# Re-timing of the recurrence and expert-FFN overlap: step positions on TensorE and ScalarE, and the order of layernorm work on VectorE and GpSimd

A Trainium2 kernel in raw Bass, reviewed for correctness before it was run.

## The reference

~~~python
import numpy as np
import jax
import jax.numpy as jnp
def _softmax(x, axis=-1):
    return jax.nn.softmax(x, axis=axis)
def _gelu(x):
    return jax.nn.gelu(x, approximate=True)
def _silu(x):
    return jax.nn.silu(x)
def _sigmoid(x):
    return jax.nn.sigmoid(x)
def _layernorm(x, axis=-1, eps=1e-05):
    m = jnp.mean(x, axis=axis, keepdims=True)
    v = jnp.var(x, axis=axis, keepdims=True)
    return (x - m) / jnp.sqrt(v + eps)
def _scatter_add(tgt, idx, src, axis=0):
    return tgt.at[idx].add(src)
def _segment_sum(src, seg, n):
    return jax.ops.segment_sum(src, seg, n)
kernel_name = 'mk_hybrid_d1_jaxref_r8_7ec2b7'
def setup_inputs(seed: int=0):
    np.random.seed(seed)
    _w = jnp.asarray
    def _L0_attn_a_setup():
        import jax, jax.numpy as jnp
        import numpy as np
        N_SCALES = 11
        D4 = [0.4829629131445341, 0.8365163037378079, 0.2241438680420134, -0.1294095225512604]
        B, N, D, H = (4, 256, 128, 16)
        HD = D // H
        def _shift(t, offset):
            return jnp.pad(t, ((0, 0), (0, 0), (offset, 0), (0, 0)))[:, :, :t.shape[2], :]
        key = jax.random.key(seed)
        ks = jax.random.split(key, 10)
        s = 0.02
        return {'x': jax.random.normal(ks[0], (B, N, D), jnp.float32), 'W_qkv': jax.random.normal(ks[1], (3 * D, D), jnp.float32) * s, 'b_qkv': jnp.zeros((3 * D,), jnp.float32), 'W_out': jax.random.normal(ks[2], (D, D), jnp.float32) * s, 'b_out': jnp.zeros((D,), jnp.float32), 'W_gate': jax.random.normal(ks[3], (D, D), jnp.float32) * s, 'b_gate': jnp.full((D,), 2.0, jnp.float32), 'scale_gain': jnp.zeros((N_SCALES, H), jnp.float32), 'W_qscale': jax.random.normal(ks[4], (N_SCALES, HD), jnp.float32) * 0.01, 'identity_bypass': jnp.full((H,), -4.0, jnp.float32)}
    _L0_attn_a_in = _L0_attn_a_setup()
    def _L0_attn_b_setup():
        import jax, jax.numpy as jnp
        import numpy as np
        LN_EPS = 1e-05
        key = jax.random.key(seed)
        ks = jax.random.split(key, 4)
        B_, S, D = (32, 128, 128)
        return {'x': jax.random.normal(ks[0], (B_, S, D), dtype=jnp.float32), 'A': jax.random.normal(ks[1], (D, D), dtype=jnp.float32) * 0.01, 'B': jax.random.normal(ks[2], (D, D), dtype=jnp.float32) * 0.01, 'C': jax.random.normal(ks[3], (D, D), dtype=jnp.float32) * 0.01, 'gamma': jnp.ones((D,), dtype=jnp.float32), 'beta': jnp.zeros((D,), dtype=jnp.float32)}
    _L0_attn_b_in = _L0_attn_b_setup()
    def _L0_ffn_setup():
        import jax, jax.numpy as jnp
        import numpy as np
        DIM, HIDDEN, E = (128, 512, 8)
        B, L = (2, 256)
        key = jax.random.key(seed)
        ks = jax.random.split(key, 6)
        s_in = 1.0 / np.sqrt(DIM)
        s_h = 1.0 / np.sqrt(HIDDEN)
        return {'x': jax.random.normal(ks[0], (B, L, DIM), dtype=jnp.float32), 'Wg': jax.random.uniform(ks[1], (E, DIM), jnp.float32, -s_in, s_in), 'W1': jax.random.uniform(ks[2], (E, DIM, HIDDEN), jnp.float32, -s_in, s_in), 'b1': jax.random.uniform(ks[3], (E, HIDDEN), jnp.float32, -s_in, s_in), 'W2': jax.random.uniform(ks[4], (E, HIDDEN, DIM), jnp.float32, -s_h, s_h), 'b2': jax.random.uniform(ks[5], (E, DIM), jnp.float32, -s_h, s_h)}
    _L0_ffn_in = _L0_ffn_setup()
    _d = {'L0_attn_a_x': _L0_attn_a_in['x'], 'L0_attn_a_W_qkv': _L0_attn_a_in['W_qkv'], 'L0_attn_a_b_qkv': _L0_attn_a_in['b_qkv'], 'L0_attn_a_W_out': _L0_attn_a_in['W_out'], 'L0_attn_a_b_out': _L0_attn_a_in['b_out'], 'L0_attn_a_W_gate': _L0_attn_a_in['W_gate'], 'L0_attn_a_b_gate': _L0_attn_a_in['b_gate'], 'L0_attn_a_scale_gain': _L0_attn_a_in['scale_gain'], 'L0_attn_a_W_qscale': _L0_attn_a_in['W_qscale'], 'L0_attn_a_identity_bypass': _L0_attn_a_in['identity_bypass'], 'L0_attn_b_A': _L0_attn_b_in['A'], 'L0_attn_b_B': _L0_attn_b_in['B'], 'L0_attn_b_C': _L0_attn_b_in['C'], 'L0_attn_b_gamma': _L0_attn_b_in['gamma'], 'L0_attn_b_beta': _L0_attn_b_in['beta'], 'L0_ffn_Wg': _L0_ffn_in['Wg'], 'L0_ffn_W1': _L0_ffn_in['W1'], 'L0_ffn_b1': _L0_ffn_in['b1'], 'L0_ffn_W2': _L0_ffn_in['W2'], 'L0_ffn_b2': _L0_ffn_in['b2']}
    _x0 = _d['L0_attn_a_x']
    _d['L0_attn_a_x'] = jax.random.normal(jax.random.fold_in(jax.random.key(seed), 1), (16, 512, 128), dtype=_x0.dtype)
    del _x0
    return _d
def reference(L0_attn_a_x, L0_attn_a_W_qkv, L0_attn_a_b_qkv, L0_attn_a_W_out, L0_attn_a_b_out, L0_attn_a_W_gate, L0_attn_a_b_gate, L0_attn_a_scale_gain, L0_attn_a_W_qscale, L0_attn_a_identity_bypass, L0_attn_b_A, L0_attn_b_B, L0_attn_b_C, L0_attn_b_gamma, L0_attn_b_beta, L0_ffn_Wg, L0_ffn_W1, L0_ffn_b1, L0_ffn_W2, L0_ffn_b2):
    def _L0_attn_a_ref(x, W_qkv, b_qkv, W_out, b_out, W_gate, b_gate, scale_gain, W_qscale, identity_bypass):
        import jax, jax.numpy as jnp
        import numpy as np
        N_SCALES = 11
        D4 = [0.4829629131445341, 0.8365163037378079, 0.2241438680420134, -0.1294095225512604]
        B, N, D, H = (4, 256, 128, 16)
        HD = D // H
        def _shift(t, offset):
            return jnp.pad(t, ((0, 0), (0, 0), (offset, 0), (0, 0)))[:, :, :t.shape[2], :]
        Bx, Nx, Dx = x.shape
        qkv = x @ W_qkv.T + b_qkv
        q, k, v = jnp.split(qkv, 3, axis=-1)
        q = q.reshape(Bx, Nx, H, HD).transpose(0, 2, 1, 3)
        k = k.reshape(Bx, Nx, H, HD).transpose(0, 2, 1, 3)
        v = v.reshape(Bx, Nx, H, HD).transpose(0, 2, 1, 3)
        q_offset = jnp.einsum('bhnd,sd->bhns', q, W_qscale)
        prior = scale_gain.T[None, :, None, :]
        gains = jax.nn.softmax(q_offset + prior, axis=-1)
        out = jnp.zeros_like(q)
        for j in range(N_SCALES):
            d = 1 << j
            g_j = gains[:, :, :, j:j + 1]
            for tau, h_coef in enumerate(D4):
                offset = d * tau
                if offset >= Nx:
                    continue
                k_s = k if offset == 0 else _shift(k, offset)
                v_s = v if offset == 0 else _shift(v, offset)
                qk = jnp.sum(q * k_s, axis=-1, keepdims=True)
                out = out + g_j * h_coef * qk * v_s
        bypass = jax.nn.softplus(identity_bypass)[None, :, None, None]
        local_qk = jnp.sum(q * k, axis=-1, keepdims=True)
        out = out + bypass * local_qk * v
        gathered = out.transpose(0, 2, 1, 3).reshape(Bx, Nx, Dx)
        gate = jax.nn.sigmoid(x @ W_gate.T + b_gate)
        return gathered * gate @ W_out.T + b_out
    def _L0_attn_b_ref(x, A, B, C, gamma, beta):
        import jax, jax.numpy as jnp
        import numpy as np
        LN_EPS = 1e-05
        batch, seq_len, d = x.shape
        xb = jnp.einsum('bsd,ed->sbe', x, B)
        def step(h, xb_t):
            h = jnp.tanh(h @ A.T + xb_t)
            y = h @ C.T
            return (h, y)
        h0 = jnp.zeros((batch, d), dtype=x.dtype)
        _, ys = jax.lax.scan(step, h0, xb)
        out = jnp.transpose(ys, (1, 0, 2)) + x
        mu = jnp.mean(out, axis=-1, keepdims=True)
        var = jnp.mean(jnp.square(out - mu), axis=-1, keepdims=True)
        return (out - mu) * jax.lax.rsqrt(var + LN_EPS) * gamma + beta
    def _L0_ffn_ref(x, Wg, W1, b1, W2, b2):
        import jax, jax.numpy as jnp
        import numpy as np
        DIM, HIDDEN, E = (128, 512, 8)
        B, L = (2, 256)
        gate_logits = jnp.einsum('bld,ed->ble', x, Wg)
        top1 = jnp.argmax(gate_logits, axis=-1)
        out = jnp.zeros_like(x)
        for e in range(E):
            mask = (top1 == e)[..., None]
            h = jax.nn.gelu(jnp.einsum('bld,dh->blh', x, W1[e]) + b1[e], approximate=False)
            y = jnp.einsum('blh,hd->bld', h, W2[e]) + b2[e]
            out = jnp.where(mask, y, out)
        return out
    x = L0_attn_a_x
    x = x + _L0_attn_a_ref(_layernorm(x, axis=-1), L0_attn_a_W_qkv, L0_attn_a_b_qkv, L0_attn_a_W_out, L0_attn_a_b_out, L0_attn_a_W_gate, L0_attn_a_b_gate, L0_attn_a_scale_gain, L0_attn_a_W_qscale, L0_attn_a_identity_bypass)
    x = x + _L0_ffn_ref(_layernorm(x, axis=-1), L0_ffn_Wg, L0_ffn_W1, L0_ffn_b1, L0_ffn_W2, L0_ffn_b2)
    x = x + _L0_attn_b_ref(_layernorm(x, axis=-1), L0_attn_b_A, L0_attn_b_B, L0_attn_b_C, L0_attn_b_gamma, L0_attn_b_beta)
    x = x + _L0_ffn_ref(_layernorm(x, axis=-1), L0_ffn_Wg, L0_ffn_W1, L0_ffn_b1, L0_ffn_W2, L0_ffn_b2)
    return x
_drawn_inputs = setup_inputs
def setup_inputs(seed=0):
    import zlib
    import numpy as np
    out = dict(_drawn_inputs(seed))
    spreads = {'L0_attn_a_b_qkv': (0.0, 0.443),
     'L0_attn_a_b_out': (0.0, 0.1),
     'L0_attn_a_b_gate': (2.0, 0.6),
     'L0_attn_a_scale_gain': (0.0, 0.8),
     'L0_attn_a_identity_bypass': (-4.0, 0.6),
     'L0_attn_b_gamma': (1.0, 0.2),
     'L0_attn_b_beta': (0.0, 0.1)}
    factors = {'L0_attn_a_W_qkv': 3.324,
     'L0_attn_a_W_out': 3.277,
     'L0_attn_a_W_gate': 8.0,
     'L0_attn_a_W_qscale': 8.0,
     'L0_attn_b_A': 8.0,
     'L0_attn_b_B': 4.987,
     'L0_attn_b_C': 5.377}
    for name, (base, spread) in spreads.items():
        noise = np.random.default_rng([zlib.crc32(name.encode()), seed]).standard_normal(out[name].shape)
        drawn = base * np.exp(spread * noise) if base else spread * noise
        out[name] = jnp.asarray(drawn.astype(out[name].dtype))
    for name, factor in factors.items():
        out[name] = (out[name] * factor).astype(out[name].dtype)
    return out
~~~

## The kernel before

This version passed the check below.

Parts that the change does not touch are left out, as marked.

~~~python
from collections import namedtuple
from contextlib import ExitStack
import numpy as np
import concourse.bass as bass
from concourse import mybir
F32 = mybir.dt.float32
F32R = mybir.dt.float32r
I32 = mybir.dt.int32
ACT = mybir.ActivationFunctionType
ALU = mybir.AluOpType
X_AXIS = mybir.AxisListType.X
ds = bass.ds
P = 128
NB, NT, D, H, NS, NE, NH = 16, 512, 128, 16, 11, 8, 512
HD = D // H
TILES = NB * NT // P
TT = P // NB
CT = 32
CW = CT * NB
TPC = CW // P
CHUNKS = NT // CT
Job = namedtuple("Job", "first chunks tiles slots")
# ... lines 23 to 25 left out
PACK = 8
assert NE == 8
JOB = [job(0, 4), job(4, 4), job(8, 4), job(12, 4)] + [job(0, 4), job(4, 4), job(8, 4), job(12, 2), job(14, 2)]
JOBS, PASS1 = len(JOB), 4
CHUNKS_BEFORE = [sum(x.chunks for x in JOB[:n]) for n in range(JOBS + 1)]
TILES_BEFORE = [sum(x.tiles for x in JOB[:n]) for n in range(JOBS + 1)]
SLOTS_BEFORE = [sum(x.slots for x in JOB[:n]) for n in range(JOBS + 1)]
GT, ST = max(x.tiles for x in JOB), max(x.slots for x in JOB)
GC = GT * P // CW
HC = NH // P
RING = 8
EPS = 1e-5
D4 = [0.4829629131445341, 0.8365163037378079, 0.2241438680420134, -0.1294095225512604]
POW = [1 << m for m in range(9)]
TRI = [3 << m for m in range(8)]
PAD = 96 * NB
C_ID, C_UP, C_BLK, C_SEL = 0, 128, 256, 384
C_HM = C_SEL + 64
C_REV = C_HM + H
C_KT = C_REV + NE
C_SI = C_KT + GT
C_PW = C_SI + ST
C_KEPT = C_PW + ST
C_ESEL = C_KEPT
C_ALL = C_ESEL + 8 * P
# ... lines 51 to 66 left out
class Steps:
    def __init__(self, eng, sem):
        self.eng, self.sem, self.base, self.n = eng, sem, 0, 0
    def enter(self, start, i, per):
        self.base, self.n = i * per + start, 0
    def leave(self, total):
        self.base, self.n = 0, total
    def done(self, ins):
        ins.then_inc(self.sem, 1)
        self.n += 1
    def wait(self):
        self.eng.wait_ge(self.sem, self.base + self.n)
def active(i):
    last = CT * (i + 1) - 1
    g0 = [m for m in range(8) if POW[m] <= last]
    g1 = [m for m in range(8) if TRI[m] <= last]
    return g0, g1, POW[8] <= last
def products_of(i):
    g0, g1, g2 = active(i)
    return 1 + len(g0) + len(g1) + int(g2)
def pool_products(i):
    return min(4, len(active(i)[1]) - 1) + int(active(i)[2])
RANGES = [(1, 2), (2, 3), (3, 4), (4, 6), (6, 8), (8, 12), (12, CHUNKS - 1)]
for _lo, _hi in RANGES:
    assert all(active(x) == active(_lo) for x in range(_lo, _hi))
POOL_BEFORE = [sum(pool_products(x) for x in range(i)) for i in range(CHUNKS + 1)]
PRODUCTS_BEFORE = [sum(products_of(x) for x in range(i)) for i in range(CHUNKS + 1)]
def chunk_of(slot, h):
    return None if slot.pair is None else 2 * slot.pair + h
Slot = namedtuple("Slot", "tiles prep gather pair")
SLOTS = [
    Slot(None, 0, None, None),
    Slot(0, 1, None, None),
    Slot(1, 2, None, 0),
    Slot(2, 3, 1, 1),
    Slot(3, 4, 2, 2),
    Slot(4, None, 3, 3),
    Slot(None, 5, 4, 4),
    Slot(5, None, None, 5),
    Slot(None, 6, 5, 6),
    Slot(6, 7, None, 7),
    Slot(7, 8, 6, None),
    Slot(8, None, 7, None),
]
PREP_STEPS = [14 + 4 * q for q in range(GC)]
LEAD = 3
def pieces_after(n, h, k):
    lead = LEAD if h == 0 else 0
    if k < lead:
        return []
    steps, half = CT - lead, JOB[n].slots // 2
    at = range((k - lead) * 5 * half // steps, (k - lead + 1) * 5 * half // steps)
    return [(h * half + p // 5, p % 5) for p in at]
def build(nc, a, consts, out):
    with ExitStack() as ctx:
        def sb(name, shape, dt=F32):
            return ctx.enter_context(nc.sbuf_tensor(name, shape, dt))
        def sem(name):
            return ctx.enter_context(nc.semaphore(name))
        xs = [nc.dram_tensor(f"sorted_x{f}", (ST * P, D), F32, kind="Internal").ap() for f in range(2)]
        ys = [nc.dram_tensor(f"sorted_y{f}", (ST * P, D), F32, kind="Internal").ap() for f in range(2)]
        X = sb("X", [P, TILES * D])
        XN = sb("XN", [P, TILES * D])
        cst = sb("cst", [P, C_KEPT])
        w2 = sb("w2", [P, NE * HC * D])
        b1T = sb("b1T", [P, NE * HC])
        b2bc = sb("b2bc", [P, NE * D])
        wgT = sb("wgT", [P, 32])
        projT = sb("projT", [P, 4 * D])
        outT = sb("outT", [P, D])
        abcT = sb("abcT", [P, 3 * D])
        qkvb = sb("qkvb", [P, 4])
        halfgb = sb("halfgb", [P, 1])
        brow = sb("brow", [P, 3 * D])
        zero = sb("zero", [P, 512])
        ones = sb("ones", [P, P])
        mqs = sb("mqs", [P, H * NS])
        prow = sb("prow", [1, H * NS])
        byp = sb("byp", [P, 6])
        blkw = sb("blkw", [P, P])
        esel = sb("esel", [P, 8 * P], F32R)
        nums = sb("nums", [P, 4])
        raw = sb("raw", [P, TILES * 6])
        mean = sb("mean", [P, TILES])
        rstd = sb("rstd", [P, TILES])
        raw2 = sb("raw2", [P, TPC * 6])
        mean2 = sb("mean2", [P, TPC])
        rstd2 = sb("rstd2", [P, TPC])
        raw3 = sb("raw3", [P, TPC * 6])
        mean3 = sb("mean3", [P, TPC])
# ... lines 157 to 165 left out
        K = sb("K", [P, PAD + NB * NT])
        V = sb("V", [P, PAD + NB * NT])
# ... lines 168 to 173 left out
        NPROD, NTERM = 5, 6
# ... lines 175 to 212 left out
        bank = [ctx.enter_context(nc.psum_tensor(f"bank{j}", [P, 512], F32)) for j in range(8)]
# ... lines 214 to 222 left out
        S = {n: sem(n) for n in names}
# ... lines 224 to 321 left out
        def _(pool):
# ... lines 323 to 348 left out
            MOMENTS = 4
            def statistics_of(r):
                pool.wait_ge(S["stats"], (r + 1) * GC)
                ts = slice(r * GT, (r + 1) * GT)
                moments(raw[:, r * GT * 6:(r + 1) * GT * 6], mean[:, ts], rstd[:, ts], GT).then_inc(S["rstd"], 1)
# ... lines 354 to 367 left out
                    if j > 1:
                        pool.wait_ge(S["terms_added"], adds + (j - 1))
                    nc.gpsimd.tensor_tensor(acc, acc if j > 1 else term[0], term[j % NTERM],
                                            ALU.add).then_inc(S["terms_added"], 1)
            statistics_of(0)
            chunk(0, 0, 1)
            for lo, hi in RANGES:
                if lo < CHUNKS // GC:
                    statistics_of(lo)
                with pool.Fori(lo, hi) as i:
                    chunk(i, lo, i + 1)
            chunk(CHUNKS - 1, CHUNKS - 1, None)
            def scatter(n):
                pool.wait_ge(S["f_xn"], CHUNKS_BEFORE[n + 1])
                pool.wait_ge(S["f_slots_ready"], 2 * n + 1)
                if n < 2:
                    pool.wait_ge(S["zeros_written"], 16 * 2 * ((ST + 3) // 4))
                else:
                    pool.wait_ge(S["f_hidden"], SLOTS_BEFORE[n - 1])
                for t in range(JOB[n].tiles):
                    g = JOB[n].first * TPC + t
                    at = TILES_BEFORE[n] + t
                    nc.gpsimd.indirect_dma_start(
                        out=xs[n % 2], out_offset=bass.IndirectOffsetOnAxis(ap=slot_i[:, at:at + 1], axis=0),
                        in_=XN[:, g * D:(g + 1) * D], in_offset=None).then_inc(S["f_scattered"], 16)
            def gather(n):
                pool.wait_ge(S["f_scattered"], 16 * TILES_BEFORE[n + 1])
                for u in range(2):
                    pool.wait_ge(ys_out[u], 16 * SLOTS_BEFORE[n + 1] // 2)
                for t in range(JOB[n].tiles):
                    g = JOB[n].first * TPC + t
                    at = TILES_BEFORE[n] + t
                    nc.gpsimd.indirect_dma_start(
                        out=XN[:, g * D:(g + 1) * D], out_offset=None, in_=ys[n % 2],
                        in_offset=bass.IndirectOffsetOnAxis(ap=slot_i[:, at:at + 1], axis=0),
                    ).then_inc(S["f_gathered"], 16)
            def moments_in(c):
                pool.wait_ge(S["r_stats"], c + 1)
                moments(raw3[:], mean3[:], rstd3[:], TPC).then_inc(S["r_rstd"], 1)
            def moments_out(c):
                pool.wait_ge(S["r_stats2"], c + 1)
                moments(raw2[:], mean2[:], rstd2[:], TPC).then_inc(S["r_rstd2"], 1)
            def recurrence_moments(c):
                if c is not None:
                    if c > 0:
                        moments_out(c - 1)
                    if c + 1 < CHUNKS:
                        moments_in(c + 1)
            for slot in SLOTS:
                if slot.pair == 0:
                    gather(0)
                    moments_in(0)
                recurrence_moments(chunk_of(slot, 0))
                if slot.prep == JOBS - 1:
                    moments_out(CHUNKS - 1)
                if slot.prep is not None:
                    pool.wait_ge(S["f_stats"], CHUNKS_BEFORE[slot.prep + 1])
                    w = JOB[slot.prep].tiles
                    moments(raw[:, 0:6 * w], mean[:, 0:w], rstd[:, 0:w], w).then_inc(S["f_rstd"], 1)
                if slot.gather is not None:
                    gather(slot.gather)
                recurrence_moments(chunk_of(slot, 1))
                if slot.prep is not None:
                    scatter(slot.prep)
            gather(JOBS - 1)
        @block.scalar
        def _(act):
            def load(dst, src):
                act.dma_start(dst, src).then_inc(S["weights_in"], 16)
            for j in range(3):
                load(wload[:, j * D:(j + 1) * D], a["W_qkv"][j * D:(j + 1) * D, :])
            for j, n in enumerate(["W_gate", "W_out", "A", "B", "C"]):
                load(wload[:, (3 + j) * D:(4 + j) * D], a[n])
            load(small[0:NE, 0:D], a["Wg"])
            load(small[0:32, P:2 * P], a["b1"].rearrange("e (c p) -> (e c) p", p=P))
            with nc.allow_non_contiguous_dma(reason="a few small vectors become columns"):
                load(qkvb[:, 0:3], a["b_qkv"].rearrange("(a p) -> p a", p=P))
                load(qkvb[:, 3:4], a["b_gate"].rearrange("(p a) -> p a", a=1))
                load(byp[:, 0:1], bass.AP(a["identity_bypass"].tensor, 0, [[1, H], [0, HD], [1, 1]]))
                load(srows.rearrange("s (h i) -> s h i", i=HD),
                     bass.AP(a["W_qscale"].tensor, 0, [[HD, NS], [0, H], [1, HD]]))
                load(prow[:].rearrange("a (h s) -> a h s", h=H), bass.AP(a["scale_gain"].tensor, 0, [[0, 1], [1, H], [H, NS]]))
            for j, n in enumerate(["b_out", "gamma", "beta"]):
                act.dma_start(brow[:, j * D:(j + 1) * D], a[n].partition_broadcast(P)).then_inc(S["norm_in"], 16)
            step = Steps(act, S["act_step"])
            act.wait_ge(S["weights_in"], 16 * 15)
            step.done(nc.scalar.activation(byp[:, 1:2], byp[:, 0:1], ACT.Abs))
            step.wait()
            step.done(nc.scalar.activation(byp[:, 2:3], byp[:, 1:2], ACT.Exp, scale=-1.0))
            step.wait()
            nc.scalar.activation(byp[:, 3:4], byp[:, 2:3], ACT.Ln, bias=1.0).then_inc(S["softplus"], 1)
            act.wait_ge(S["setup_done"], 1)
# ... lines 460 to 522 left out
                act.wait_ge(S["f_lT_psum"], CHUNKS_BEFORE[n + 1])
                act.wait_ge(S["f_lg_psum"], n)
                h = 32 * JOB[n].chunks
                nc.scalar.activation(lT[0:h, :], bank[4][0:h, :], ACT.Copy).then_inc(S["f_lT"], 1)
            def turned(n, s):
                u = s % 2
                act.wait_ge(S["f_transposed"], SLOTS_BEFORE[n] + s + 1)
                if SLOTS_BEFORE[n] + s >= 2:
                    act.wait_ge(S["f_hidden"], SLOTS_BEFORE[n] + s - 1)
                nc.scalar.activation(xTb[u], bank[0][:, 0:P], ACT.Copy).then_inc(S["f_turned"], 1)
            def gelu(n, s, half, words):
                u = s % 2
                e = expert(words, s)
                act.wait_ge(S["f_hidden"], SLOTS_BEFORE[n] + s + 1)
                if SLOTS_BEFORE[n] + s >= 2:
                    act.wait_ge(S["f_y_psum"], SLOTS_BEFORE[n] + s - 1)
                for c in (2 * half, 2 * half + 1):
                    last = nc.scalar.activation(hT[u][:, c * P:(c + 1) * P], bank[2 + u][:, c * P:(c + 1) * P],
                                                ACT.Gelu, bias=b1T[:, ds(e * HC + c, 1)])
                if half:
                    last.then_inc(S["f_gelu"], 1)
            def state(c, k):
                act.wait_ge(S["step_psum"], c * CT + k + 1)
                nc.scalar.activation(hid[c % 2][:, k * NB:(k + 1) * NB], bank[6 + c % 2][:, k * NB:(k + 1) * NB],
                                     ACT.Tanh).then_inc(S["h_ready"], 1)
            for slot in SLOTS:
                for h in range(2):
                    c = chunk_of(slot, h)
                    for k in range(CT):
                        if c is not None:
                            state(c, k)
                        if slot.tiles is not None:
                            if h == 0 and k == LEAD:
                                act.wait_ge(S["f_slots_ready"], 2 * slot.tiles + 2)
                                words = packed_experts(act, slot.tiles)
                                turned(slot.tiles, 0)
                            for s, part in pieces_after(slot.tiles, h, k):
                                if part == 1 and s + 1 < JOB[slot.tiles].slots:
                                    turned(slot.tiles, s + 1)
                                if part >= 3:
                                    gelu(slot.tiles, s, part - 3, words)
                        if slot.prep is not None and h == 0:
                            if k in PREP_STEPS[:JOB[slot.prep].chunks]:
                                tokens_out(slot.prep, PREP_STEPS.index(k))
                            if k == CT - 2:
                                logits_out(slot.prep)
        @block.tensor
        def _(pe):
            pe.wait_ge(S["consts_in"], 32)
            pe.wait_ge(S["weights_in"], 16 * 15)
            for j in range(8):
                nc.tensor.transpose(bank[j // 4][:, (j % 4) * P:(j % 4 + 1) * P], wload[:, j * D:(j + 1) * D], ident)
            nc.tensor.transpose(bank[2][:, 0:NE], small[0:NE, 0:D], ident[0:NE, 0:NE])
            nc.tensor.transpose(bank[2][:, 32:64], small[0:32, P:2 * P], ident[0:32, 0:32])
            nc.tensor.transpose(bank[2][:, 64:64 + NS], srows, ident[0:NS, 0:NS]).then_inc(S["wT_psum"], 1)
            pe.wait_ge(S["filled"], 1)
            pe.wait_ge(S["setup_done"], 1)
            pe.wait_ge(S["norm_in"], 16 * 3)
            def tokens(n):
                pe.wait_ge(S["xn_ready"], n + 1)
                for c in range(TPC):
                    last = nc.tensor.transpose(bank[0][:, c * P:(c + 1) * P], xn[0][:, c * D:(c + 1) * D], ident)
                last.then_inc(S["xT_psum"], 1)
            def keys_values(n, j):
                if j == 0:
                    pe.wait_ge(S["xT_ready"], n + 1)
                nc.tensor.matmul(bank[2 + j][:], projT[:, (1 + j) * D:(2 + j) * D], xnT[:],
                                 start=True, stop=True).then_inc(S["kv_psum"], 1)
            def queries(n):
                nc.tensor.matmul(bank[1][:], projT[:, 0:D], xnT[:], start=True, stop=True).then_inc(S["q_psum"], 1)
            def logits(n):
                pe.wait_ge(S["q_ready"], n + 1)
                pe.wait_ge(S["kv_ready"], n * 2 + 2)
                w = H * NS
                for c in range(TPC):
                    dst = bank[2 + c // 2][:, (c % 2) * w:(c % 2 + 1) * w]
                    nc.tensor.matmul(dst, qT[:, c * P:(c + 1) * P], mqs[:], start=True, stop=False)
                    last = nc.tensor.matmul(dst, ones[0:1, :], prow[:], start=False, stop=True)
                last.then_inc(S["logits"], 1)
            def weight_rows(n, first, end):
                pe.wait_ge(S["weights_ready"], n + 1)
                for c in range(first, end):
                    cs = slice(c * P, (c + 1) * P)
                    nc.tensor.transpose(bank[2][:, cs], w01[0][:, cs], ident)
                    nc.tensor.transpose(bank[3][:, cs], w01[1][:, cs], ident)
                    last = nc.tensor.transpose(bank[0][0:H, cs], w8[:, c * H:(c + 1) * H], ident)
                if end == TPC:
                    last.then_inc(S["rows_psum"], 1)
            def output(n):
# ... lines 612 to 618 left out
            def chunk(i, kind, nxt):
# ... lines 620 to 659 left out
                for g, ms in enumerate((g0, g1, [0] if g2 else [])):
                    if ms and g < 2:
                        pe.wait_ge(S[f"a{g}_low"], i + 1)
                    for k, m in enumerate(ms):
# ... lines 664 to 673 left out
                        nc.tensor.matmul(bank[6 + j % 2][:], lhs, al[g][:], start=False, stop=True).then_inc(
                            S["spread_ready"], 1)
                        if nxt is not None and (g, k) == (0, 0):
                            logits(nxt)
                        if later(i) and (g, k) == (0, 2):
                            output(i - 1)
                        if nxt is not None and j >= 9 and j - 9 < TPC:
                            if later(i) and j == 9:
                                pe.wait_ge(S["resid"], i)
                            weight_rows(nxt, j - 9, TPC if j == products_of(kind) - 1 else j - 8)
# ... lines 684 to 749 left out
            def piece(n, s, part, words):
                if part == 0 and s + 1 < JOB[n].slots:
                    turn(n, s + 1)
                if part in (1, 2):
                    hidden(n, s, part - 1)
                if part in (3, 4) and s > 0:
                    result(n, s - 1, part - 3, words)
            def recurrence_columns(c):
                pe.wait_ge(S["r_xn"], c + 1)
                if c > 1:
                    pe.wait_ge(S["r_stats2"], c - 1)
                columns(bank[1], c * CW).then_inc(S["r_xT_psum"], 1)
            def recurrence_inputs(c):
                pe.wait_ge(S["r_xT"], c + 1)
                nc.tensor.matmul(bank[6 + c % 2][:], abcT[:, D:2 * D], xrT, start=True, stop=True,
                                 skip_group_check=True).then_inc(S["r_xb"], 1)
            def recurrence_output(c):
                u = c % 2
                for k in range(TPC):
                    last = nc.tensor.matmul(bank[1][:, k * D:(k + 1) * D], hid[u][:, k * P:(k + 1) * P],
                                            abcT[:, 2 * D:3 * D], start=True, stop=True)
                last.then_inc(S["r_y"], 1)
            def recurrence_step(c, k):
                u = c % 2
                prev = hid[u][:, (k - 1) * NB:k * NB] if k else hid[1 - u][:, CW - NB:CW]
                pe.wait_ge(S["h_ready"], c * CT + k + 1)
                for q in range(4):
                    last = nc.tensor.matmul(bank[6 + u][32 * q:32 * q + 32, k * NB:(k + 1) * NB],
                                            abcT[:, 32 * q:32 * q + 32], prev, start=False, stop=True,
                                            skip_group_check=True)
                last.then_inc(S["step_psum"], 1)
            pe.wait_ge(S["w2_in"], 32)
            for slot in SLOTS:
                if slot.pair == 0:
                    recurrence_columns(0)
                    recurrence_inputs(0)
                for h in range(2):
                    c = chunk_of(slot, h)
                    for k in range(CT):
                        if c is not None:
                            recurrence_step(c, k)
                            if k == 2 and c > 0:
                                if h == 1 and slot.prep is not None:
                                    pe.wait_ge(S["f_lg"], slot.prep + 1)
                                recurrence_output(c - 1)
                            if k == 10 and c + 1 < CHUNKS:
                                recurrence_columns(c + 1)
                            if k == 20 and c + 1 < CHUNKS:
                                recurrence_inputs(c + 1)
                        if slot.tiles is not None:
                            if h == 0 and k == LEAD:
                                pe.wait_ge(S["f_slots_ready"], 2 * slot.tiles + 2)
                                words = packed_experts(pe, slot.tiles)
                                turn(slot.tiles, 0)
                            for s, part in pieces_after(slot.tiles, h, k):
                                piece(slot.tiles, s, part, words)
                        if slot.prep is not None and h == 0:
                            if k == PREP_STEPS[0] and c is not None:
                                pe.wait_ge(S["r_xT"], c + 2)
                            if k == PREP_STEPS[0] and slot.prep == JOBS - 1:
                                pe.wait_ge(S["r_stats2"], CHUNKS)
                            if k in PREP_STEPS[:JOB[slot.prep].chunks]:
                                prep_columns(slot.prep, PREP_STEPS.index(k))
                            if k - 2 in PREP_STEPS[:JOB[slot.prep].chunks]:
                                prep_logits(slot.prep, PREP_STEPS.index(k - 2))
                            if k == CT - 1:
                                logit_rows(slot.prep)
                        if slot.prep is not None and h == 1 and k == 4:
                            counts(slot.prep)
                if slot.tiles is not None:
                    for half in range(2):
                        result(slot.tiles, JOB[slot.tiles].slots - 1, half, words)
                if slot.pair == CHUNKS // 2 - 1:
                    pe.wait_ge(S["h_ready"], CHUNKS * CT + 1)
                    recurrence_output(CHUNKS - 1)
        @block.vector
        def _(dve):
            V_ = nc.vector
            step = Steps(dve, S["dve_step"])
            V_.memset(zero[:], 0.0)
            V_.memset(ones[:], 1.0).then_inc(S["filled"], 1)
            V_.memset(K[:, 0:PAD], 0.0)
            V_.memset(V[:, 0:PAD], 0.0)
            step.done(V_.memset(wgT[:], 0.0))
            dve.wait_ge(S["consts_in"], 32)
            V_.tensor_copy(esel[:], eload)
            dve.wait_ge(S["filled"], 1)
            dve.wait_ge(S["weights_in"], 16 * 15)
            V_.tensor_scalar(halfgb[:], qkvb[:, 3:4], 0.5, None, ALU.mult)
            dve.wait_ge(S["softplus"], 1)
            step.done(V_.scalar_tensor_tensor(out=byp[:, 4:5], in0=byp[:, 0:1], scalar=0.0, in1=byp[:, 3:4],
                                              op0=ALU.max, op1=ALU.add))
            step.wait()
            step.done(V_.tensor_scalar(byp[:, 5:6], byp[:, 4:5], D4[0], None, ALU.add))
            step.wait()
            V_.tensor_scalar(blkw[:], cst[:, C_BLK:C_BLK + P], byp[:, 5:6], None, ALU.mult)
            dve.wait_ge(S["wT_psum"], 1)
            V_.tensor_copy(projT[:], bank[0][:])
            V_.tensor_tensor(mqs[:].rearrange("p (h s) -> p h s", h=H),
                             cst[:, C_HM:C_HM + H].unsqueeze(2).broadcast_to([P, H, NS]),
                             bank[2][:, 64:64 + NS].unsqueeze(1).broadcast_to([P, H, NS]), ALU.mult)
            V_.tensor_scalar(outT[:], bank[1][:, 0:D], 0.5, None, ALU.mult)
            V_.tensor_copy(abcT[:], bank[1][:, D:4 * D])
            step.wait()
            V_.tensor_copy(wgT[:, 0:NE], bank[2][:, 0:NE])
            V_.tensor_copy(b1T[:], bank[2][:, 32:64]).then_inc(S["setup_done"], 1)
            dve.wait_ge(S["setup_done"], 1)
            def statistics(src, raw_of, ready):
                for c in range(TPC):
                    last = V_.bn_stats(raw_of(c), src(c))
                last.then_inc(ready, 1)
            def stats(r):
                for n in range(r * GC, (r + 1) * GC):
                    dve.wait_ge(x_in[n % 4], 16 * TPC * (n // 4 + 1))
                    statistics(lambda c: X[:, n * CW + c * D:n * CW + (c + 1) * D],
# ... lines 865 to 912 left out
            STEPS = 3
            def chunk(i, kind, nxt):
# ... lines 915 to 966 left out
                for j in range(1, n):
                    make_term(j)
                    if later(i) and j == 5:
                        residual(i - 1)
                    if nxt is not None:
# ... lines 972 to 984 left out
            for lo, hi in RANGES:
                start = step.n
                if lo < CHUNKS // GC:
                    stats(lo)
                    dve.wait_ge(S["rstd"], lo + 1)
# ... lines 990 to 998 left out
            def normalised(chunk, t, mu, rs, ready):
# ... lines 1000 to 1003 left out
                last.then_inc(ready, 1)
            def prep_stats(n, q):
                at = (JOB[n].first + q) * CW
                statistics(lambda c: X[:, at + c * D:at + (c + 1) * D],
# ... lines 1008 to 1094 left out
            def add_results(n):
# ... lines 1096 to 1098 left out
                dve.wait_ge(S["f_added"], n + 1)
            def in_stats(c):
                at = c * CW
                statistics(lambda k: X[:, at + k * D:at + (k + 1) * D], lambda k: raw3[:, 6 * k:6 * k + 6], S["r_stats"])
            def in_normalise(c):
                dve.wait_ge(S["r_rstd"], c + 1)
                normalised(c, 0, mean3, rstd3, S["r_xn"])
# ... lines 1106 to 1112 left out
                dve.wait_ge(S["r_xn"], c + 1)
                if c:
                    dve.wait_ge(S["r_out"], c)
                step.done(V_.tensor_tensor(res, XN[:, c * CW:(c + 1) * CW], bank[1][:], ALU.add))
                step.wait()
                statistics(lambda k: res[:, k * D:(k + 1) * D], lambda k: raw2[:, 6 * k:6 * k + 6], S["r_stats2"])
            def out_residual(c):
                dve.wait_ge(S["r_rstd2"], c + 1)
                for k in range(TPC):
                    last = V_.tensor_scalar(res[:, k * D:(k + 1) * D], res[:, k * D:(k + 1) * D],
                                            mean2[:, k:k + 1], rstd2[:, k:k + 1], ALU.subtract, ALU.mult)
                step.done(last)
                step.wait()
                r3 = res.rearrange("p (c d) -> p c d", d=D)
                step.done(V_.tensor_tensor(r3, r3, bc_out(brow[:, D:2 * D]), ALU.mult))
                step.wait()
                step.done(V_.tensor_tensor(r3, r3, bc_out(brow[:, 2 * D:3 * D]), ALU.add))
                step.wait()
                at = c * CW
                V_.tensor_tensor(X[:, at:at + CW], X[:, at:at + CW], res, ALU.add).then_inc(S["r_out"], 1)
            dve.wait_ge(S["w2_in"], 32)
            V_.memset(hid[1][:, CW - NB:CW], 0.0).then_inc(S["h_ready"], 1)
            for slot in SLOTS:
                if slot.pair == 0:
                    add_results(0)
                    in_stats(0)
                    in_normalise(0)
                    in_columns(0)
                for h in range(2):
                    c, n = chunk_of(slot, h), slot.prep if h == 0 else None
                    chunks = 0 if n is None else JOB[n].chunks
                    tiles = iter(())
                    if slot.tiles is not None:
                        half = JOB[slot.tiles].slots // 2
                        tiles = iter(range(half - 1) if h == 0 else range(half - 1, 2 * half))
                    def results(count):
                        for _ in range(count):
                            s = next(tiles, None)
                            if s is not None:
                                result(slot.tiles, s, words)
                    early = chunks if n is None or n < PASS1 else chunks - 1
                    if slot.tiles is not None and h == 0:
                        dve.wait_ge(S["f_slots_ready"], 2 * slot.tiles + 2)
                        words = packed_experts(dve, slot.tiles)
                    if h == 1 and slot.prep is not None:
                        choose(slot.prep)
                    if c is not None and c > 0:
                        out_stats(c - 1)
                    if c is not None and c + 1 < CHUNKS:
                        in_stats(c + 1)
                    for q in range(early):
                        prep_stats(n, q)
                    if n == JOBS - 1:
                        out_stats(CHUNKS - 1)
                        out_residual(CHUNKS - 1)
                        dve.wait_ge(S["r_out"], CHUNKS)
                    results(1)
                    if c is not None and c > 0:
                        out_residual(c - 1)
                        dve.wait_ge(S["r_out"], c)
                    for q in range(early, chunks):
                        prep_stats(n, q)
                    if c is not None and c + 1 < CHUNKS:
                        in_normalise(c + 1)
                    results(1)
                    if h == 1 and slot.prep is not None:
                        experts_tiles(slot.prep)
                        results(1)
                        token_slots(slot.prep)
                        results(1)
                        tile_experts(slot.prep)
                        results(1)
                    if c is not None and c + 1 < CHUNKS:
                        in_columns(c + 1)
                    for q in range(chunks):
                        prep_normalise(n, q)
                        results(1)
                    results(ST)
                    if h == 0 and slot.gather is not None:
                        add_results(slot.gather)
            add_results(JOBS - 1)
_ARGS = {
    "x": "L0_attn_a_x", "W_qkv": "L0_attn_a_W_qkv", "b_qkv": "L0_attn_a_b_qkv", "W_out": "L0_attn_a_W_out",
    "b_out": "L0_attn_a_b_out", "W_gate": "L0_attn_a_W_gate", "b_gate": "L0_attn_a_b_gate",
    "scale_gain": "L0_attn_a_scale_gain", "W_qscale": "L0_attn_a_W_qscale",
    "identity_bypass": "L0_attn_a_identity_bypass", "A": "L0_attn_b_A", "B": "L0_attn_b_B", "C": "L0_attn_b_C",
    "gamma": "L0_attn_b_gamma", "beta": "L0_attn_b_beta", "Wg": "L0_ffn_Wg", "W1": "L0_ffn_W1", "b1": "L0_ffn_b1",
    "W2": "L0_ffn_W2", "b2": "L0_ffn_b2",
}
def kernel(**inputs):
    import concourse.bacc as _bacc
    from concourse.bass_utils import run_bass_kernel_spmd as _run
    nc = _bacc.Bacc("TRN2", target_bir_lowering=False, num_devices=1)
    arrays, args = {}, {}
    for short, name in _ARGS.items():
        arr = np.ascontiguousarray(inputs[name])
        arrays[f"in_{short}"] = arr
        args[short] = nc.dram_tensor(f"in_{short}", arr.shape, mybir.dt.from_np(arr.dtype), kind="ExternalInput").ap()
    arrays["in_consts"] = constants()
    consts = nc.dram_tensor("in_consts", (P, C_ALL), F32, kind="ExternalInput").ap()
    out = nc.dram_tensor("out_x", (NB, NT, D), F32, kind="ExternalOutput").ap()
    build(nc, args, consts, out)
    r = _run(nc, [arrays], core_ids=[0])
    return r.results[0]["out_x"]
~~~

## The change

The change shortens the critical path of the tanh recurrence while expert tiles and the next job's routing share the engines. The next chunk's input statistics and normalisation move ahead of the previous chunk's output layernorm, on both VectorE and GpSimd, so `recurrence_columns` and `recurrence_inputs` find their data ready. FFN pieces start at step 6, the routing transposes are spaced three steps apart instead of four, and logits and counts move to steps where their inputs should already exist. The arithmetic is unchanged.

~~~diff
--- before.py
+++ after.py
@@ -107,10 +107,10 @@
     Slot(6, 7, None, 7),
     Slot(7, 8, 6, None),
     Slot(8, None, 7, None),
 ]
-PREP_STEPS = [14 + 4 * q for q in range(GC)]
-LEAD = 3
+PREP_STEPS = [16 + 3 * q for q in range(GC)]
+LEAD = 6
 def pieces_after(n, h, k):
     lead = LEAD if h == 0 else 0
     if k < lead:
         return []
@@ -408,12 +408,12 @@
                 pool.wait_ge(S["r_stats2"], c + 1)
                 moments(raw2[:], mean2[:], rstd2[:], TPC).then_inc(S["r_rstd2"], 1)
             def recurrence_moments(c):
                 if c is not None:
+                    if c + 1 < CHUNKS:
+                        moments_in(c + 1)
                     if c > 0:
                         moments_out(c - 1)
-                    if c + 1 < CHUNKS:
-                        moments_in(c + 1)
             for slot in SLOTS:
                 if slot.pair == 0:
                     gather(0)
                     moments_in(0)
@@ -563,9 +563,9 @@
                                     gelu(slot.tiles, s, part - 3, words)
                         if slot.prep is not None and h == 0:
                             if k in PREP_STEPS[:JOB[slot.prep].chunks]:
                                 tokens_out(slot.prep, PREP_STEPS.index(k))
-                            if k == CT - 2:
+                            if k == CT - 4:
                                 logits_out(slot.prep)
         @block.tensor
         def _(pe):
             pe.wait_ge(S["consts_in"], 32)
@@ -791,11 +791,11 @@
                             if k == 2 and c > 0:
                                 if h == 1 and slot.prep is not None:
                                     pe.wait_ge(S["f_lg"], slot.prep + 1)
                                 recurrence_output(c - 1)
-                            if k == 10 and c + 1 < CHUNKS:
+                            if k == 13 and c + 1 < CHUNKS:
                                 recurrence_columns(c + 1)
-                            if k == 20 and c + 1 < CHUNKS:
+                            if k == 18 and c + 1 < CHUNKS:
                                 recurrence_inputs(c + 1)
                         if slot.tiles is not None:
                             if h == 0 and k == LEAD:
                                 pe.wait_ge(S["f_slots_ready"], 2 * slot.tiles + 2)
@@ -811,11 +811,11 @@
                             if k in PREP_STEPS[:JOB[slot.prep].chunks]:
                                 prep_columns(slot.prep, PREP_STEPS.index(k))
                             if k - 2 in PREP_STEPS[:JOB[slot.prep].chunks]:
                                 prep_logits(slot.prep, PREP_STEPS.index(k - 2))
-                            if k == CT - 1:
+                            if k == CT - 2:
                                 logit_rows(slot.prep)
-                        if slot.prep is not None and h == 1 and k == 4:
+                        if slot.prep is not None and h == 1 and k == 6:
                             counts(slot.prep)
                 if slot.tiles is not None:
                     for half in range(2):
                         result(slot.tiles, JOB[slot.tiles].slots - 1, half, words)
@@ -1153,28 +1153,29 @@
                     early = chunks if n is None or n < PASS1 else chunks - 1
                     if slot.tiles is not None and h == 0:
                         dve.wait_ge(S["f_slots_ready"], 2 * slot.tiles + 2)
                         words = packed_experts(dve, slot.tiles)
+                    if c is not None and c + 1 < CHUNKS:
+                        in_stats(c + 1)
                     if h == 1 and slot.prep is not None:
                         choose(slot.prep)
+                        results(1)
+                    for q in range(early):
+                        prep_stats(n, q)
                     if c is not None and c > 0:
                         out_stats(c - 1)
-                    if c is not None and c + 1 < CHUNKS:
-                        in_stats(c + 1)
-                    for q in range(early):
-                        prep_stats(n, q)
                     if n == JOBS - 1:
                         out_stats(CHUNKS - 1)
                         out_residual(CHUNKS - 1)
                         dve.wait_ge(S["r_out"], CHUNKS)
                     results(1)
+                    if c is not None and c + 1 < CHUNKS:
+                        in_normalise(c + 1)
                     if c is not None and c > 0:
                         out_residual(c - 1)
                         dve.wait_ge(S["r_out"], c)
                     for q in range(early, chunks):
                         prep_stats(n, q)
-                    if c is not None and c + 1 < CHUNKS:
-                        in_normalise(c + 1)
                     results(1)
                     if h == 1 and slot.prep is not None:
                         experts_tiles(slot.prep)
                         results(1)
~~~

## The check

The check is the build for the chip, then a run in the instruction-level simulator with its race detector on. The run must end, and the outputs must be finite and agree with the reference within bounds. The ways it can end:

A. it passes
B. a data race: two accesses to the same memory (SBUF, PSUM or DRAM) that nothing orders, a PSUM bank conflict among them
C. a semaphore race: a wait that different increments can meet, or an increment or clear that is not ordered with a wait and can change what the wait sees
D. deadlock or hang: instructions wait on each other for ever, whether the build finds the cycle, the simulator stops, or the run times out
E. NaN or inf turns up in an output or on the way
F. wrong values: finite, but they differ from the reference by more than the check allows
G. a read of memory that was never written or still holds another tile's data, or an access out of bounds
H. the build refuses the kernel: no space, an operand or instruction that the hardware rules do not allow, or a check of the builder such as low-precision accumulation
I. the chip stops the program with an error

## The review, before the run

The edit moves work inside fixed per-engine programs. The risks are a wait cycle, a lost reuse guarantee on bank 1, and statistics buffers overwritten early. With `GC` = 4, `PREP_STEPS` is 16, 19, 22, 25. A 16-tile job is taken as 24 slots and an 8-tile job as 16, since `job` is not shown.

**Deadlock, h = 0.** TensorE blocks at k = 13 on `r_xn`. VectorE first runs `out_stats` (`r_y`, issued at k = 2) and one `results(1)`.
- Result s is complete at piece 5s+9. Before k = 13, 7*60//26 = 16 pieces are issued, so results 0 and 1 are out and one is needed.
- `in_columns` needs two results and the k = 13 transposes, and TensorE next blocks on `r_xT` at k = 16 or 18. This closes.
- `prep_normalise` q = 0..3 needs 2, 3, 4, 5 results. By k = 16, 25 pieces (four results) are out; by k = 19, 32 pieces (five).
- The tightest case is `Slot(7, 8, 6, None)`. By k = 16, 11*40//26 = 16 pieces give exactly the two results needed. By k = 19, 21 pieces give the three needed.

**Deadlock, h = 1.** `choose` now precedes an extra `results(1)`.
- Result 11 is piece 4 of this half, at k = 2. It comes after TensorE's wait on `f_lg`, which `choose` satisfies first.
- `out_stats` needs `r_y`, also at k = 2.
- Result 12 is out at k = 5, before the k = 13 block.
- `counts` at k = 6 precedes result 13 at k = 7 and `experts_tiles`.
- `in_columns` now follows six results, through s = 16, which is piece 29. Before k = 18, 18*60//32 = 33 pieces are issued. Even if y has one PSUM buffer, every VectorE result precedes the TensorE piece that would need it.

**Bank 1.** `recurrence_output` at k = 2 is read by `out_stats`. `recurrence_columns(c+1)` waits `r_stats2` ≥ c. The first routing transpose at k = 16 waits `r_xT` ≥ c+2, and 13 < 16 keeps the producer ahead of that wait. For the last job, `r_stats2` ≥ `CHUNKS` guards it. Columns and logits still alternate: 16/18, 19/21, 22/24, 25/27.

**Logits.** The last `prep_logits` is at 27, ScalarE's `logits_out` at 28 and `logit_rows` at 30, so producers precede consumers. ScalarE also waits `f_lT_psum`.

**Banks 6 and 7.** `recurrence_inputs(c+1)` at k = 18 clears the bank of chunk c-1. TensorE's first step of chunk c already waited for that chunk's last tanh.

**Statistics buffers.** `in_stats(c+1)` overwrites `raw3` after `in_normalise(c)` waited `r_rstd`. GpSimd overwrites `mean3` only after `r_stats` ≥ c+2, which VectorE raises after that normalisation. GpSimd's new order matches VectorE's, and input and output moments have separate buffers and semaphores.

**X and XN.** `in_stats` at the top of h = 1 follows `add_results`, which ends in `dve.wait_ge(S["f_added"], n + 1)`. Early `prep_stats` in pass 2 reads chunks whose `out_residual` ended in an `r_out` wait at least one half earlier. The late chunk still follows the current one. `in_normalise(c+1)` writes a different chunk from those `out_residual(c-1)` and the pending gather or scatter touch.

**Counts and shapes.** `pieces_after` still covers every piece, since at k = 31 the bound is 26*5*half//26. Increments per semaphore are unchanged. With no tiles, the added `results(1)` draws from an empty iterator.

**Numerics and memory.** No new buffer, dtype, operand or arithmetic appears.

**Least trusted place.** `counts`, now at k = 6, is least trusted: its PSUM bank and inner waits are not shown. It now falls after `hidden(14, 1)` instead of between the two halves of `result(12)`, which is no worse. It keeps its order against every bank 1 access on TensorE.

A 0.88, B 0.04, C 0.01, D 0.05, E 0.002, F 0.01, G 0.004, H 0.003, I 0.001.

Forecast: A.

## The result

The version deadlocked.

~~~text
DeadlockException: Deadlock detected!
simulate(): machine quiescent with 18 timeline(s) still parked — deadlock:
  core 0 I-12378: parked on SemWait { wait: SyncWait { sync_type: semaphore, id: 154, ant_name: Some("step_psum"), wait_mode: sem_ge_imm, wait_value: Some(236), wait_reg: None }, receive_overhead_ns: 8 }
  core 0 I-12380: parked on DeviceAcquire { device: Engine { engine: Activation, component: WAIT_STAGE }, role: OTHER, parts: DeviceParts { mask: 65535, mode: 0 } }
  core 0 I-24428: parked on SemWait { wait: SyncWait { sync_type: semaphore, id: 178, ant_name: Some("f_y_ready"), wait_mode: sem_ge_imm, wait_value: Some(110), wait_reg: None }, receive_overhead_ns: 12 }
  core 0 I-34473: parked on SemWait { wait: SyncWait { sync_type: semaphore, id: 151, ant_name: Some("r_xT_psum"), wait_mode: sem_ge_imm, wait_value: Some(9), wait_reg: None }, receive_overhead_ns: 11 }
  core 0 I-36646: parked on SemWait { wait: SyncWait { sync_type: semaphore, id: 178, ant_name: Some("f_y_ready"), wait_mode: sem_ge_reg, wait_value: None, wait_reg: Some("SP_tmp_2681") }, receive_overhead_ns: 0 }
  core 0 I-6231: parked on SemWait { wait: SyncWait { sync_type: semaphore, id: 148, ant_name: Some("r_stats"), wait_mode: sem_ge_imm, wait_value: Some(10), wait_reg: None }, receive_overhead_ns: 35 }
  core 0 I-6232: parked on DeviceAcquire { device: Engine { engine: Pool, component: WAIT_STAGE }, role: OTHER, parts: DeviceParts { mask: 65535, mode: 0 } }
  core 0 I-6233: parked on DeviceAcquire { device: Engine { engine: Pool, component: WAIT_STAGE }, role: OTHER, parts: DeviceParts { mask: 65535, mode: 0 } }
  core 0 I-6235: parked on DeviceAcquire { device: Engine { engine: Pool, component: WAIT_STAGE }, role: OTHER, parts: DeviceParts { mask: 65535, mode: 0 } }
  core 0 I-6236: parked on DeviceAcquire { device: Engine { engine: Pool, component: WAIT_STAGE }, role: OTHER, parts: DeviceParts { mask: 65535, mode: 0 } }
  core 0 I-6237: parked on DeviceAcquire { device: Engine { engine: Pool, component: WAIT_STAGE }, role: OTHER, parts: DeviceParts { mask: 65535, mode: 0 } }
  core 0 I-6239: parked on DeviceAcquire { device: Engine { engine: Pool, component: WAIT_STAGE }, role: OTHER, parts: DeviceParts { mask: 65535, mode: 0 } }
  core 0 I-6240: parked on DeviceAcquire { device: Engine { engine: Pool, component: WAIT_STAGE }, role: OTHER, parts: DeviceParts { mask: 65535, mode: 0 } }
  core 0 I-6242: parked on DeviceAcquire { device: Engine { engine: Pool, component: WAIT_STAGE }, role: OTHER, parts: DeviceParts { mask: 65535, mode: 0 } }
[cut]
~~~

## The repair

A later version passed the same check. Against the failing version:

~~~diff
--- before.py
+++ after.py
@@ -1177,18 +1177,20 @@
                         prep_stats(n, q)
                     results(1)
                     if h == 1 and slot.prep is not None:
                         experts_tiles(slot.prep)
                         results(1)
                         token_slots(slot.prep)
                         results(1)
                         tile_experts(slot.prep)
                         results(1)
+                    elif h == 1:
+                        results(2)
                     if c is not None and c + 1 < CHUNKS:
                         in_columns(c + 1)
                     for q in range(chunks):
                         prep_normalise(n, q)
                         results(1)
                     results(ST)
                     if h == 0 and slot.gather is not None:
                         add_results(slot.gather)
             add_results(JOBS - 1)
~~~

## Why

**Where each engine stopped.** ScalarE waits for `step_psum` ≥ 236. In `state`, `c * CT + k + 1` = 236 gives chunk 7, step k = 11. TensorE therefore stopped after `recurrence_step(7, 10)` and before step 11 completed. Chunk 7 is the second half (h = 1) of `Slot(4, None, 3, 3)`, which has tiles but no `prep`.

**TensorE, in code order.** Job 4 starts at slot 96 if each earlier job has 24 slots, which the wait value below supports. In this half `pieces_after` has no lead, and `half` is 12.
- At k = 10 the pieces are p = 18 and 19, since 10*60//32 = 18 and 11*60//32 = 20.
- They are s = 15, parts 3 and 4, so `result(n, s - 1, part - 3, words)` is `result` of slot 14.
- The parked wait on `f_y_ready` ≥ 110 is 96 + 14: slots 0 to 13 must be evacuated. This matches one y buffer in PSUM.
- `recurrence_columns(8)`, whose `r_xT_psum` increment is the ninth, now comes later, at `if k == 13 and c + 1 < CHUNKS:`.

**VectorE, in code order.** The h = 0 half drains `range(half - 1)`, slots 0 to 10. In h = 1 with no `prep`, the program runs `results(1)` (slot 11), `results(1)` (slot 12), then `in_columns(8)`. That makes 13 evacuations, so `f_y_ready` stands at 109. VectorE is parked on `r_xT_psum` ≥ 9. Slot 13 is taken only after `in_columns`.

**The cycle.** TensorE at k = 10 needs slot 13 from VectorE, which is behind `in_columns(8)`. VectorE needs the transposes that TensorE issues at k = 13, behind that same result. GpSimd, waiting for `r_stats` ≥ 10, is already at `moments_in(9)` for chunk 8. It, ScalarE and the SP store only follow.

**Why the earlier version ran.** There `recurrence_columns` sat at k = 10 and came before that step's pieces. Only p = 0 to 17 preceded it. The last result among them is slot 13, which needs 109, exactly what VectorE had given. The VectorE reorder left two results before `in_columns` in this half, so moving the step from 10 to 13 is what closed the cycle.

**The repair.** It adds `elif h == 1:` with `results(2)` before `in_columns`. Slots 13 and 14 are then evacuated, and `f_y_ready` reaches 111. Before k = 13 TensorE issues p = 0 to 23, since 13*60//32 = 24. The last, s = 16 part 3, is `result` of slot 15 and needs 111. TensorE issues the two results that the new calls take at k = 7 and k = 10, before its step k = 13, and the repaired version passed the check. This is a cure, with no result to spare. The two added lines are the whole diff. They also cover chunk 11 in `Slot(5, None, None, 5)`, which has the same shape and which the failing run never reached.

**Not settled.** The wait in TensorE's `result`, the `f_y_ready` increment and the body of `in_columns` are in left-out lines. They are inferred from names, wait values and the repair. Part of the list of parked timelines is cut.

## On a chip

Yes: the wait cycle is in the kernel's own semaphores and engine program order, so a chip should hang at the same point and the run would time out. The Trainium skill's page "Debugging Trainium Hangs" names an unsatisfiable set of semaphore waits as a cause of kernel hangs; no chip run is shown.

## The review in hindsight

The step that failed is "`in_columns` now follows six results, through s = 16". Four of those six sit under `if h == 1 and slot.prep is not None:`: the one after `choose` and the three around `experts_tiles`, `token_slots` and `tile_experts`. The review carried that count to every second half. `SLOTS` prints two entries with tiles, a pair and `prep` None: `Slot(4, None, 3, 3)` and `Slot(5, None, None, 5)`. There only slots 11 and 12 precede `in_columns`.

The sentence "Even if y has one PSUM buffer, every VectorE result precedes the TensorE piece that would need it" was therefore never tested on those rows. With the review's own 24 slots and the one-buffer case, p = 18 at k = 10 is `result` of slot 14 and needs slot 13, before the transposes at k = 13. The `counts` call it trusted least plays no part, since this slot has no `prep`. The h = 0 count with two results does close. D was given only 0.05.

## What to carry to other kernels

When a producer moves to a later step of a fixed schedule, count everything the engine now does before it, and check that each wait among those items can be met by work the consumer does before its own wait. Repeat the count for every row of the schedule table, the rows where an optional field is None first, because conditional code there may drop the very steps that drain a buffer. A version that passes may hold with no increment to spare, as 109 against 109 did here.
